# A change to a kernel

A Trainium2 kernel in raw Bass. Each change is traced through the code before it is run; then its result is given, and at the end why.

## The inputs

From the reference program:

~~~python
kernel_name = 'mk_prb_d1_jaxref_r8_ddfff2'
_drawn_inputs = setup_inputs
def setup_inputs(seed: int=0):
    np.random.seed(seed)
    _w = jnp.asarray
    def _L0_attn_setup():
        import jax, jax.numpy as jnp
        import numpy as np
        D_MODEL = 128
        N_HEADS = 16
        HEAD_DIM = D_MODEL // N_HEADS
        ROPE_BASE = 10000.0
        def _rope(q, k):
            S, Dh = (q.shape[1], q.shape[-1])
            inv_freq = 1.0 / ROPE_BASE ** (jnp.arange(0, Dh, 2, dtype=jnp.float32) / Dh)
            t = jnp.arange(S, dtype=jnp.float32)
            freqs = jnp.outer(t, inv_freq)
            emb = jnp.concatenate([freqs, freqs], axis=-1)
            cos = jnp.cos(emb)[None, :, None, :]
            sin = jnp.sin(emb)[None, :, None, :]
            def rotate_half(v):
                v1, v2 = (v[..., :Dh // 2], v[..., Dh // 2:])
                return jnp.concatenate([-v2, v1], axis=-1)
            return (q * cos + rotate_half(q) * sin, k * cos + rotate_half(k) * sin)
        key = jax.random.key(seed)
        ks = jax.random.split(key, 5)
        B, S = (1, 512)
        scale = 1.0 / np.sqrt(D_MODEL)
        x = jax.random.normal(ks[0], (B, S, D_MODEL), dtype=jnp.float32)
        Wq = jax.random.normal(ks[1], (D_MODEL, D_MODEL), dtype=jnp.float32) * scale
        Wk = jax.random.normal(ks[2], (D_MODEL, D_MODEL), dtype=jnp.float32) * scale
        Wv = jax.random.normal(ks[3], (D_MODEL, D_MODEL), dtype=jnp.float32) * scale
        Wo = jax.random.normal(ks[4], (D_MODEL, D_MODEL), dtype=jnp.float32) * scale
        return {'x': x, 'Wq': Wq, 'Wk': Wk, 'Wv': Wv, 'Wo': Wo}
    _L0_attn_in = _L0_attn_setup()
    def _L0_ffn_setup():
        import jax, jax.numpy as jnp
        import numpy as np
        B, N, C, F, E, K = (2, 256, 128, 512, 8, 2)
        key = jax.random.key(seed)
        k = jax.random.split(key, 6)
        xavier1 = float(np.sqrt(6.0 / (C + F)))
        xavier2 = float(np.sqrt(6.0 / (F + C)))
        return {'x': jax.random.normal(k[0], (B, N, C), dtype=jnp.float32), 'router_w': jax.random.normal(k[1], (E, C), dtype=jnp.float32) * 0.01, 'w1': jax.random.uniform(k[2], (E, F, C), dtype=jnp.float32, minval=-xavier1, maxval=xavier1), 'b1': jnp.zeros((E, F), dtype=jnp.float32), 'w2': jax.random.uniform(k[3], (E, C, F), dtype=jnp.float32, minval=-xavier2, maxval=xavier2), 'b2': jnp.zeros((E, C), dtype=jnp.float32)}
    _L0_ffn_in = _L0_ffn_setup()
    _d = {'L0_attn_x': _L0_attn_in['x'], 'L0_attn_Wq': _L0_attn_in['Wq'], 'L0_attn_Wk': _L0_attn_in['Wk'], 'L0_attn_Wv': _L0_attn_in['Wv'], 'L0_attn_Wo': _L0_attn_in['Wo'], 'L0_ffn_router_w': _L0_ffn_in['router_w'], 'L0_ffn_w1': _L0_ffn_in['w1'], 'L0_ffn_b1': _L0_ffn_in['b1'], 'L0_ffn_w2': _L0_ffn_in['w2'], 'L0_ffn_b2': _L0_ffn_in['b2']}
    _x0 = _d['L0_attn_x']
    _d['L0_attn_x'] = jax.random.normal(jax.random.fold_in(jax.random.key(seed), 1), (4, 1024, 128), dtype=_x0.dtype)
    del _x0
    return _d
def setup_inputs(seed=0):
    import zlib
    import numpy as np
    out = dict(_drawn_inputs(seed))
    spreads = {'L0_ffn_b1': (0.0, 0.1), 'L0_ffn_b2': (0.0, 0.1)}
    factors = {}
    for name, (base, spread) in spreads.items():
        noise = np.random.default_rng([zlib.crc32(name.encode()), seed]).standard_normal(out[name].shape)
        drawn = base * np.exp(spread * noise) if base else spread * noise
        out[name] = jnp.asarray(drawn.astype(out[name].dtype))
    for name, factor in factors.items():
        out[name] = (out[name] * factor).astype(out[name].dtype)
    return out
~~~

## The kernel

This version passes the check below. Parts that the changes do not touch are left out, as marked.

~~~python
from contextlib import ExitStack
import concourse.bass as bass
from concourse import mybir
F32 = mybir.dt.float32
BF16 = mybir.dt.bfloat16
I32 = mybir.dt.int32
ACT = mybir.ActivationFunctionType
ALU = mybir.AluOpType
AX_X = mybir.AxisListType.X
P = 128
B, S, C = 4, 1024, 128
T = S // P
NT = B * T
H, DH = 16, 8
HG = 4
G = H // HG
UNITS = B * G
E, F = 8, 512
FC = F // P
HALF = 512
PARTS = 3
KROWS = PARTS * PARTS * DH
KALL = KROWS + 2
SCALE = DH ** -0.5
BIG = 1e30
EPS = 1e-5
SLOTS = 2 * B * S
ROUND = P
TILES = SLOTS // P + E
WIDE = F + FC + F
LAST = UNITS - G
class Steps:
    def __init__(self, eng, sem, base=0):
        self.eng, self.sem, self.base, self.n = eng, sem, base, 0
    def done(self, ins):
        ins.then_inc(self.sem, 1)
        self.n += 1
    def settle(self):
        self.eng.wait_ge(self.sem, self.base + self.n)
def past(n):
    return not (isinstance(n, int) and n == 0)
def more(u, n):
    return not isinstance(u, int) or u + n < UNITS
def all_units(eng, unit, between_first=None, before_last=None):
    for r in range(G):
        unit(r, r)
    if between_first:
        between_first()
    with eng.Fori(1, B - 1) as b:
        for r in range(G):
            unit(b * G + r, r)
    if before_last:
        before_last()
    for r in range(G):
        unit(LAST + r, r)
def all_tiles(eng, tile):
    for r in range(4):
        tile(r, r)
    with eng.Fori(1, TILES // 4 - 1) as i:
        for r in range(4):
            tile(i * 4 + r, r)
    for r in range(4):
        tile(TILES - 4 + r, r)
def more_sequences(b):
    return not isinstance(b, int) or b + 1 < B
def max_items():
    items = [(0, [0, 1, 2, 3], P), (1, [0, 1, 2, 3], 2 * P)]
    items += [(qb, hs, HALF) for qb in (2, 3) for hs in ([0, 1], [2, 3])]
    items += [(qb, [h], 2 * HALF) for qb in range(4, T) for h in range(HG)]
    return items
def attention_steps():
    return [(c, kb, max(0, kb - 4 * c) * P) for c in range(2) for kb in range(4 * c + 4)]
def plan_items(items, steps, first, turn):
    cols = [HG * (HALF - q0) for _, _, q0 in steps]
    ns = len(steps)
# ... lines 76 to 90 left out
def block_program(nc, x, w_projs, router, w_experts, b2, rope_t, consts, out,
                  parts_d, heads_d, slots_in_d, slots_out_d, sums_d):
    ctx = ExitStack()
    with ctx:
        def sb(name, shape, dt=F32):
            return ctx.enter_context(nc.sbuf_tensor(name, shape, dt))
        def psum(name, shape):
            return ctx.enter_context(nc.psum_tensor(name, shape, F32))
        def sem(name):
            return ctx.enter_context(nc.semaphore(name))
        ITEMS, STEPS = max_items(), attention_steps()
        NI, NS = len(ITEMS), len(STEPS)
        MI = NI + 1
        early = sb("early", [P, E * WIDE])
        x_all = early[:, 0:NT * C].rearrange("p (t c) -> p t c", c=C)
        tq, tk, qr, kr = (early[:, NT * C + i * S:NT * C + (i + 1) * S] for i in range(4))
        w_all = early[:]
        xn_all = sb("xn_all", [P, NT, C])
        acc = xn_all
        tiles_s = sb("tiles_s", [P, T, C])
        xn = tiles_s[:]
# ... lines 112 to 116 left out
        qsplit = sb("qsplit", [P, PARTS, S], BF16)
        ksplit = sb("ksplit", [P, PARTS, S], BF16)
# ... lines 119 to 137 left out
        NCONST = 3 * P + E + NT * E + TILES
# ... lines 139 to 148 left out
        eps_s = sb("eps_s", [P, 1])
        table_s = sb("table_s", [P, 2])
        zeros = sb("zeros", [P, C])
        stacks = [sb(f"stack{i}", [P, 2, HG, S], BF16) for i in range(4)]
        qstk = [t[0:KALL, 0, :, :] for t in stacks]
        kstk = [t[0:KALL, 1, :, :] for t in stacks]
        probs = [sb(f"probs{i}", [P, HG, HALF]) for i in range(3)]
        vst = [sb(f"vst{i}", [P, T, HG, 32]) for i in range(2)]
        oraw = [xnT[:, i * HALF:(i + 1) * HALF] for i in range(2)]
        mx = [sb(f"mx{i}", [P, HG, T]) for i in range(2)]
        mneg = [sb(f"mneg{i}", [P, P], BF16) for i in range(2)]
        mrow = [sb(f"mrow{i}", [2 * HG * T, P], BF16) for i in range(2)]
        gT = ksplit[:].rearrange("p a s -> p (a s)").bitcast(F32)[:, 8 * C:10 * C].rearrange(
            "p (a q) -> p a q", q=P)
        xt = [tiles_s[:, i, :] for i in range(4)]
        xtT = [tiles_s[:, 4 + i, :] for i in range(2)]
        w_s = [staged[:, i, :] for i in range(2)]
        hid = [qsplit[:].rearrange("p a s -> p (a s)").bitcast(F32)[:, i * F:(i + 1) * F] for i in range(2)]
        yst = [ksplit[:].rearrange("p a s -> p (a s)").bitcast(F32)[:, i * C:(i + 1) * C] for i in range(4)]
        got = [ksplit[:].rearrange("p a s -> p (a s)").bitcast(F32)[:, (4 + i) * C:(5 + i) * C] for i in range(4)]
        late = [t[:].rearrange("p a h s -> p (a h s)").bitcast(F32) for t in stacks[0:2]]
        heads_s = [late[b // 2][:, (b % 2) * 2 * S:(b % 2) * 2 * S + S] for b in range(B)]
        over_s = [late[b // 2][:, (b % 2) * 2 * S + S:(b % 2 + 1) * 2 * S] for b in range(B)]
        sums_s = tiles_s[:, 0:B, :]
        bank = ctx.enter_context(nc.psum_tensor("bank", [P, 8, HALF], F32))
        pair = [bank[:, 2 * i:2 * i + 2, :].rearrange("p a b -> p (a b)") for i in range(4)]
        st = [bank[:, i, :] for i in range(3)]
        pv = bank[:, 3, :]
        ms = [pair[2], pair[3]]
        names = """w_loaded tab_loaded const_loaded ln_halves ln_stats ln_std ln_rstd xn_ready xn_kept xnT_made xnT_ready q_made qs_made k_made ks_made v_made logits_made v_copied
        logits_copied roped q_first q_rest k_first k_rest q_split k_split q_used qs_used k_used ks_used
        scratch_written zeros_ready slots_zeroed eps_ready table_loaded
# ... lines 181 to 196 left out
        FIRST, TURN = 8, 7
        LEAD = 2
        plan = plan_items(ITEMS, STEPS, FIRST, TURN)
        HALFWAY = (LAST + 1) * MI + sum(ahead == 2 for step in plan for ahead, _ in step)
        def st_of(n):
            return st[n % 3]
        def gather_order(n):
            return n // 4 * 2 + n % 2, n // 2 % 2
        @block.sync
        def _(sp):
            def load_x(b):
                sp.dma_start(x_all[:, b * T:(b + 1) * T, :],
                             x[b * S:(b + 1) * S, :].rearrange("(t p) c -> p t c", p=P)).then_inc(x_loaded[b], 16)
            load_x(0)
            sp.dma_start(const_s[:], consts).then_inc(s["const_loaded"], 16)
            sp.dma_start(w_proj[:], w_projs).then_inc(s["w_loaded"], 16)
            sp.dma_start(w_router[:], router).then_inc(s["w_loaded"], 16)
            load_x(1)
            for n in range(2):
                sp.dma_start(tabs[:, n, :], rope_t[n:n + 1, :, :].broadcast_to([H, DH, S])
                             ).then_inc(s["tab_loaded"], 16)
            for b in range(2, B):
                load_x(b)
            def keep_sequence(b):
                sp.wait_ge(s["xn_ready"], b + 1)
                sp.dma_start(xn_all[:, bass.ds(b * T, T), :], xn).then_inc(s["xn_kept"], 16)
                for n, (ready, tile) in enumerate(((s["q_split"], qsplit), (s["k_split"], ksplit))):
                    sp.wait_ge(ready, b + 1)
                    for a in range(PARTS):
                        sp.dma_start(parts_d[n, bass.ds(b * G, G), :, a, :, :].rearrange("g h d s -> (g h) d s"),
                                     tile[:, a, :]).then_inc(s["scratch_written"], 16)
            def load_stacks(u, r):
                def rows(n, at, part, count):
                    src = parts_d[n, bass.ds(u, 1), :, part:part + count, :, :].rearrange("o h a d s -> (o a d) h s")
                    sp.dma_start((qstk, kstk)[n][r][at * DH:(at + count) * DH, :, :], src).then_inc(stack_loaded[r], 16)
                for turn in range(PARTS):
                    rows(1, turn * PARTS, 0, PARTS)
                    rows(0, turn * PARTS, turn, PARTS - turn)
                    if turn:
                        rows(0, turn * PARTS + PARTS - turn, 0, turn)
            def store_max_rows(u, par):
                sp.wait_ge(s["scores_read"], (u + 1) * MI)
                for n in range(2):
                    sp.dma_start(qstk[par][KROWS + n:KROWS + n + 1, :, :].rearrange("o h (t q) -> o (h t) q", q=P),
                                 mrow[par % 2][n * HG * T:(n + 1) * HG * T, :]).then_inc(mrow_stored[par % 2], 16)
            def store_heads(u, c):
                sp.wait_ge(s["heads_copied"], 2 * u + c + 1)
                for h in range(HG):
                    sp.dma_start(heads_d[bass.ds(u, 1), h, :, c * HALF:(c + 1) * HALF].rearrange("u r q -> (u r) q"),
                                 oraw[c][32 * h:32 * h + DH + 1, :]).then_inc(heads_stored[c], 16)
# ... lines 247 to 270 left out
            def load_sums(b):
                src = heads_d[b * G:(b + 1) * G, :, DH, :].rearrange("g h (k q) -> (g h) k q", q=P)
                sp.dma_start(sums_s[:, b, :], src).then_inc(s["sums_loaded"], 16)
            def spread_sums(b):
                sp.wait_ge(s["sums_inverted"], b + 1)
                sp.dma_start(sums_d[b].rearrange("h (k q) -> (h k) q", q=P), sums_s[:, b, :]
                             ).then_inc(s["sums_stored"], 16)
                sp.wait_ge(s["sums_stored"], 16 * (b + 1))
                sp.dma_start(over_s[b], sums_d[b].unsqueeze(1).broadcast_to([H, DH, S])).then_inc(late_loaded[b], 16)
                sp.dma_start(heads_s[b], heads_d[b * G:(b + 1) * G, :, 0:DH, :].rearrange("g h d s -> (g h) d s")
                             ).then_inc(late_loaded[b], 16)
            def load_acc():
                sp.wait_ge(s["scattered"], 16 * 2 * NT)
                sp.dma_start(acc[:], x.rearrange("(t p) c -> p t c", p=P)).then_inc(s["acc_loaded"], 16)
            def load_tile(j, r):
                sp.dma_start(xt[r], slots_in_d[bass.ds(j * P, P), :]).then_inc(xt_loaded[r], 16)
            def store_tile(j, r):
                sp.wait_ge(s["y_copied"], j + 1)
                sp.dma_start(slots_out_d[bass.ds(j * P, P), :], yst[r]).then_inc(y_stored[r], 16)
            def tile(j, r):
                if past(j):
                    store_tile(j - 1, (r - 1) % 4)
                if not isinstance(j, int) or j + 4 < TILES:
                    sp.wait_ge(s["xT_made"], j + 1)
                    load_tile(j + 4, r)
            def before_tiles():
                load_acc()
                for j in range(4):
                    load_tile(j, j)
            def experts():
                all_tiles(sp, tile)
                store_tile(TILES - 1, (TILES - 1) % 4)
            keep_sequence(0)
            sp.wait_ge(s["consts_ready"], 1)
            sp.wait_ge(s["scratch_written"], 16 * 2 * PARTS)
            for b in range(1, B):
                keep_sequence(b)
                load_stacks(b - 1, b - 1)
            sp.wait_ge(s["zeros_ready"], 1)
            sp.dma_start(slots_in_d.rearrange("(j p) c -> p j c", p=P),
                         zeros[:].unsqueeze(1).broadcast_to([P, TILES, C])).then_inc(s["slots_zeroed"], 16)
            sp.wait_ge(s["scratch_written"], 16 * 2 * PARTS * B)
            store_max_rows(0, 0)
            all_units(sp, unit, before_tiles, experts)
            sp.wait_ge(heads_stored[0], 64 * UNITS)
            sp.wait_ge(heads_stored[1], 64 * UNITS)
            load_sums(B - 1)
# ... lines 318 to 321 left out
                sp.dma_start(out[b * S:(b + 1) * S, :].rearrange("(t p) c -> p t c", p=P),
                             acc[:, b * T:(b + 1) * T, :]).then_inc(s["out_stored"], 16)
            sp.wait_ge(s["out_stored"], 16 * B)
        @block.gpsimd
        def _(pool):
            k = Steps(pool, s["pool_step"])
            pool.memset(eps_s[:], EPS).then_inc(s["eps_ready"], 1)
            pool.memset(zeros[:], 0.0).then_inc(s["zeros_ready"], 1)
            pool.wait_ge(s["zeros_ready"], 1)
            def rests(b):
                for first, rest, r, parts, n in (("q_first", "q_rest", qr, qsplit, 1),
                                                 ("k_first", "k_rest", kr, ksplit, 2)):
                    pool.wait_ge(s["roped"], 2 * b + n)
                    pool.wait_ge(s[first], 2 * b + 1)
                    pool.tensor_tensor(r, r, parts[:, 0, :], ALU.subtract).then_inc(s[rest], 1)
            pool.wait_ge(s["const_loaded"], 16)
            k.done(pool.tensor_copy(ident_b[:], ident))
            k.settle()
            k.done(pool.tensor_copy(mask_b[:], const_s[:, P:2 * P]))
            k.settle()
            k.done(pool.tensor_copy(before_b[:], const_s[:, 2 * P:3 * P]))
            k.settle()
# ... lines 344 to 348 left out
            for i in range(2):
                k.done(pool.memset(mneg[i][:], 0.0))
                k.settle()
            pool.sem_inc(s["consts_ready"], 1)
            for i in range(2):
                k.done(pool.memset(vst[i][:], 0.0))
                k.settle()
                k.done(pool.memset(vst[i][:, :, :, DH:DH + 1], 1.0))
                k.settle()
            with pool.Fori(0, B) as b:
                rests(b)
            pool.wait_ge(s["k_split"], B)
            pool.memset(b2_blk, 0.0).then_inc(s["b2_zeroed"], 1)
            def scatter(n):
                k2, t = divmod(n, NT)
                pool.indirect_dma_start(out=slots_in_d, out_offset=bass.IndirectOffsetOnAxis(
                    ap=slot[:, k2, t:t + 1], axis=0), in_=xn_all[:, t, :], in_offset=None
                    ).then_inc(s["scattered"], 16)
            def gather(n):
                t, k2 = gather_order(n)
                if n >= 4:
                    pool.wait_ge(s["combined"], n - 3)
                pool.indirect_dma_start(out=got[n % 4], out_offset=None, in_=slots_out_d,
                                        in_offset=bass.IndirectOffsetOnAxis(ap=slot[:, k2, t:t + 1], axis=0)
                                        ).then_inc(gathered[n % 4], 16)
            def stage_v(u, par):
                pool.tensor_copy(vst[par][:, :, :, 0:DH],
                                 v_all[:, bass.ds(u, 1), :, :].rearrange("p o t (h d) -> p (o t) h d", d=DH)
                                 ).then_inc(s["v_staged"], 1)
# ... lines 378 to 394 left out
            def before_last():
                for r in range(4):
                    pool.wait_ge(y_stored[r], 16 * TILES // 4)
# ... lines 398 to 400 left out
            pool.wait_ge(s["routed"], 1)
            pool.wait_ge(s["xn_kept"], 16 * B)
            all_units(pool, unit, None, before_last)
        @block.scalar
        def _(act):
            def roots(begin, end):
                act.wait_ge(s["ln_stats"], end)
                t = slice(begin * T, end * T)
                nc.scalar.activation(std[:, t], mean_var[:, t, 1], ACT.Sqrt, bias=eps_s[:]).then_inc(s["ln_std"], 1)
            def turned(b):
                act.wait_ge(s["xnT_made"], b + 1)
                if past(b):
                    act.wait_ge(s["v_made"], b)
                nc.scalar.copy(xnT[:], pair[0]).then_inc(s["xnT_ready"], 1)
            def sequence(b):
                if past(b):
                    act.wait_ge(s["scratch_written"], 16 * 2 * PARTS * b)
                act.wait_ge(s["roped"], 2 * b + 1)
                nc.scalar.copy(qsplit[:, 0, :], qr).then_inc(s["q_first"], 1)
                act.wait_ge(s["roped"], 2 * b + 2)
                nc.scalar.copy(ksplit[:, 0, :], kr).then_inc(s["k_first"], 1)
                act.wait_ge(s["logits_made"], b + 1)
                nc.scalar.copy(logits[:, bass.ds(b * T, T), :],
                               pair[2][:, 0:T * E].rearrange("p (t e) -> p t e", e=E)).then_inc(s["logits_copied"], 1)
                act.wait_ge(s["v_made"], b + 1)
                nc.scalar.copy(v_all[:, bass.ds(b * G, G), :, :].rearrange("p g t e -> p t g e"),
                               pair[1].rearrange("p (t g e) -> p t g e", t=T, g=G)).then_inc(s["v_copied"], 1)
                if more_sequences(b):
                    turned(b + 1)
                act.wait_ge(s["q_rest"], b + 1)
                nc.scalar.copy(qsplit[:, 1, :], qr).then_inc(s["q_first"], 1)
                act.wait_ge(s["k_rest"], b + 1)
                nc.scalar.copy(ksplit[:, 1, :], kr).then_inc(s["k_first"], 1)
            act.wait_ge(s["eps_ready"], 1)
            nc.scalar.activation(table_s[:, 0:1], eps_s[:], ACT.Sqrt).then_inc(s["table_loaded"], 1)
            roots(0, 1)
            roots(1, 2)
            turned(0)
            roots(2, B)
            nc.scalar.activation(table_s[:, 1:2], eps_s[:], ACT.Exp).then_inc(s["table_loaded"], 1)
            sequence(0)
            with act.Fori(1, B - 1) as b:
                sequence(b)
# ... lines 444 to 446 left out
            def unit(u, begin=0, end=NS):
                for n in range(begin, end):
                    c, kb, q0 = STEPS[n]
                    if n >= 3 or past(u):
                        act.wait_ge(s["probs_used"], u * NS + n - 2)
                    for h in range(HG):
                        at = n * HG + h
                        act.wait_ge(s["scoresT_made"], u * (NS * HG) + at + 1)
                        nc.scalar.activation(probs[n % 3][:, h, q0:HALF], st_of(at)[:, 0:HALF - q0], ACT.Exp,
                                             scale=SCALE).then_inc(s["probs_made"], 1)
            def tile_T(j, r):
                act.wait_ge(s["xT_made"], j + 1)
                nc.scalar.copy(xtT[r % 2], ms[r % 2][:, 2 * P:3 * P]).then_inc(s["xT_ready"], 1)
            def stage_w1(j, r):
                e = act.value_load(expert[0:1, bass.ds(j, 1)], min_val=0, max_val=E - 1)
                if not isinstance(j, int) or j >= 2:
                    act.wait_ge(s["h_made"], 2 * (j - 1))
                    act.wait_ge(s["hid_low"], 2 * (j - 1))
                    act.wait_ge(s["hid_high"], 2 * (j - 1))
                    act.sem_inc(s["w1_free"], 1)
                nc.scalar.copy(w_s[r % 2][:, 0:F + FC], early[:, bass.ds(e * WIDE, F + FC)]).then_inc(s["w1_staged"], 1)
            def tile(j, r):
                if not isinstance(j, int) or j + 1 < TILES:
                    stage_w1(j + 1, r + 1)
                if past(j) and not (isinstance(j, int) and j < 2):
                    act.wait_ge(s["y_made"], j - 1)
                act.wait_ge(s["h_made"], 2 * j + 1)
                act.wait_ge(s["w1_staged"], j + 1)
                for f in range(FC // 2):
                    nc.scalar.activation(hid[r % 2][:, f * P:(f + 1) * P], ms[r % 2][:, f * P:(f + 1) * P], ACT.Relu,
                                         bias=w_s[r % 2][:, F + f:F + f + 1]).then_inc(s["hid_low"], 1)
                if not isinstance(j, int) or j + 1 < TILES:
                    tile_T(j + 1, r + 1)
            def experts():
                act.wait_ge(s["experts_loaded"], 16)
                tile_T(0, 0)
                stage_w1(0, 0)
                all_tiles(act, tile)
# ... lines 485 to 493 left out
        def _(dve):
            v = nc.vector
            def row_stats(b):
                dve.wait_ge(x_loaded[b], 16)
                for t in range(b * T, (b + 1) * T):
                    last = v.bn_stats(halves[:, t, :], x_all[:, t, :])
                last.then_inc(s["ln_halves"], 1)
                dve.wait_ge(s["ln_halves"], b + 1)
                for t in range(b * T, (b + 1) * T):
                    last = v.bn_aggr(mean_var[:, t, :], halves[:, t, :])
                last.then_inc(s["ln_stats"], 1)
            def normalise(b):
                dve.wait_ge(s["ln_std"], b + 1 if isinstance(b, int) and b == 0 else 3)
                cols = bass.ds(b * T, T)
                v.reciprocal(rstd[:, cols], std[:, cols]).then_inc(s["ln_rstd"], 1)
                dve.wait_ge(s["ln_rstd"], b + 1)
                if past(b):
                    dve.wait_ge(s["xnT_made"], b)
                    dve.wait_ge(s["xn_kept"], 16 * b)
                for t in range(T):
                    col = bass.ds(b * T + t, 1)
                    last = v.tensor_scalar(xn[:, t, :],
                                           x_all[:, col, :].rearrange("p o c -> p (o c)"),
                                           mean_var[:, col, 0], rstd[:, col], ALU.subtract, ALU.mult)
                last.then_inc(s["xn_ready"], 1)
            def rope(b, made, mades, used, useds, split, ps, pss, t, r):
                dve.wait_ge(s[made], b + 1)
                if past(b):
                    dve.wait_ge(s[split], b)
                v.tensor_tensor(t, ps, cos_s, ALU.mult).then_inc(s[used], 1)
                dve.wait_ge(s[mades], b + 1)
                v.tensor_tensor(r, pss, sin_s, ALU.mult).then_inc(s[useds], 1)
                dve.wait_ge(s[used], b + 1)
                dve.wait_ge(s[useds], b + 1)
                v.tensor_tensor(r, r, t, ALU.add).then_inc(s["roped"], 1)
            def sequence(b):
                rope(b, "q_made", "qs_made", "q_used", "qs_used", "q_split", pair[1], pair[2], tq, qr)
                if more_sequences(b):
                    normalise(b + 1)
                rope(b, "k_made", "ks_made", "k_used", "ks_used", "k_split", pair[3], pair[0], tk, kr)
                for first, rest, split, r, parts in (("q_first", "q_rest", "q_split", qr, qsplit),
                                                     ("k_first", "k_rest", "k_split", kr, ksplit)):
                    dve.wait_ge(s[first], 2 * b + 2)
                    dve.wait_ge(s[rest], b + 1)
                    v.tensor_tensor(parts[:, 2, :], r, parts[:, 1, :], ALU.subtract).then_inc(s[split], 1)
            row_stats(0)
            row_stats(1)
            normalise(0)
            row_stats(2)
            row_stats(3)
            dve.wait_ge(s["tab_loaded"], 16 * 2)
            sequence(0)
            with dve.Fori(1, B - 1) as b:
                sequence(b)
            sequence(B - 1)
            k = Steps(dve, s["rt_step"])
            def wide(t):
                return t.unsqueeze(2).broadcast_to([P, NT, E])
            def step(ins):
                k.done(ins)
                k.settle()
# ... lines 555 to 559 left out
            step(v.reduce_max(r_s[:, 0, :], logits[:], AX_X))
            v.tensor_tensor(m0, logits[:], wide(r_s[:, 0, :]), ALU.subtract).then_inc(s["rt_shifted"], 1)
            dve.wait_ge(s["rt_exped"], 1)
            step(v.reduce_sum(r_s[:, 1, :], m1, AX_X))
            step(v.reciprocal(r_s[:, 0, :], r_s[:, 1, :]))
            step(v.tensor_tensor(m1, m1, wide(r_s[:, 0, :]), ALU.mult))
            for n, one in enumerate((one1, one2)):
# ... lines 567 to 571 left out
                if n == 0:
                    step(v.scalar_tensor_tensor(m1, one, -2.0, m1, ALU.mult, ALU.add))
            flat = "p t e -> p (t e)"
            v.tensor_tensor(chosen_b, one1.rearrange(flat), one2.rearrange(flat), ALU.add
                            ).then_inc(s["chosen_ready"], 1)
            step(v.scalar_tensor_tensor(r_s[:, 0, :], share[:, 0, :], 1e-9, share[:, 1, :], ALU.add, ALU.add))
            step(v.reciprocal(r_s[:, 1, :], r_s[:, 0, :]))
            step(v.tensor_tensor(share[:], share[:], r_s[:, 1, :].unsqueeze(1).broadcast_to([P, 2, NT]), ALU.mult))
            step(v.tensor_tensor(gates[:], one1, wide(share[:, 0, :]), ALU.mult))
            step(v.tensor_tensor(m1, one2, wide(share[:, 1, :]), ALU.mult))
            v.tensor_tensor(gates[:], gates[:], m1, ALU.add).then_inc(s["chosen_ready"], 1)
            total, upto, place, _ = rt2
            et = "p (e t) -> p e t"
            earlier = bank[:, 0, 0:NT * E].rearrange("p (t e) -> p t e", e=E)
            inblock = bank[:, 0, NT * E:2 * NT * E].rearrange("p (t e) -> p e t", e=E)
            dve.wait_ge(s["counted"], 1)
            step(v.tensor_copy(total.rearrange(et, e=E), inblock))
            step(v.tensor_tensor_scan(upto, inner, total, 0.0, ALU.mult, ALU.add))
            count = upto.rearrange(et, e=E)[:, :, NT - 1:NT].rearrange("p e o -> p (e o)")
            step(v.tensor_scalar(r_i[:, 0, :], count, float(ROUND - 1), None, ALU.add))
            bits = ROUND.bit_length() - 1
            step(v.tensor_scalar(r_i[:, 1, :], r_i[:, 0, :], bits, bits, ALU.logical_shift_right,
                                 ALU.logical_shift_left))
            step(v.tensor_copy(r_e[:, 0, :], r_i[:, 1, :]))
            step(v.memset(r_e[:, 3, :], 1.0))
            step(v.tensor_tensor_scan(r_e[:, 1, :], r_e[:, 3, :], r_e[:, 0, :], 0.0, ALU.mult, ALU.add))
            step(v.tensor_tensor(r_e[:, 2, :], r_e[:, 1, :], r_e[:, 0, :], ALU.subtract))
            step(v.tensor_tensor(upto, upto, total, ALU.subtract))
            step(v.tensor_tensor(upto.rearrange(et, e=E), upto.rearrange(et, e=E),
                                 r_e[:, 2, :].unsqueeze(2).broadcast_to([P, E, NT]), ALU.add))
            place = place.rearrange("p (t e) -> p t e", e=E)
            step(v.tensor_tensor(place, earlier, upto.rearrange("p (e t) -> p t e", e=E), ALU.add))
            for n, one in enumerate((one1, one2)):
                step(v.tensor_tensor(m0, one, place, ALU.mult))
                step(v.reduce_sum(r_s[:, n, :], m0, AX_X))
                step(v.tensor_copy(slot[:, n, :], r_s[:, n, :]))
            dve.wait_ge(s["v_made"], B)
            step(v.tensor_tensor(below, r_e[:, 1, :].unsqueeze(1).broadcast_to([P, TILES, E]),
                                 starts.unsqueeze(2).broadcast_to([P, TILES, E]), ALU.is_le))
            step(v.reduce_sum(ends, below, AX_X))
            step(v.tensor_scalar(expert[:], ends, float(E - 1), None, ALU.min))
            dve.wait_ge(s["gT_made"], 1)
            dve.wait_ge(s["scratch_written"], 16 * 2 * PARTS * B)
            v.tensor_copy(gT.rearrange("p a b -> p (a b)"), bank[:, 1, 0:2 * P]).then_inc(s["routed"], 1)
            dve.wait_ge(s["consts_ready"], 1)
            def read_item(u, r, n):
                qb, hs, step = ITEMS[n]
                w = (qb + 1) * P
                at = ms[(r * MI + n) % 2]
                dve.wait_ge(s["scores_made"], u * MI + n + 1)
                src = at[:, 0:w] if len(hs) == 1 else at[:, 0:len(hs) * step].rearrange(
                    "p (h w) -> p h w", w=step)[:, :, 0:w]
                v.reduce_max(mx[r % 2][:, hs[0]:hs[-1] + 1, qb], src, AX_X).then_inc(s["scores_read"], 1)
            def split_max(u, r):
                dve.wait_ge(s["scores_read"], u * MI + NI)
                m = mx[r % 2][:].rearrange("p h t -> p (h t)")
                w = HG * T
                neg = mneg[r % 2]
                v.tensor_scalar(neg[:, 0:w], m, -1.0, None, ALU.mult).then_inc(s["mneg_ready"], 1)
                dve.wait_ge(s["mneg_ready"], 2 * u + 1)
                v.scalar_tensor_tensor(neg[:, w:2 * w], m, -1.0, neg[:, 0:w], ALU.mult, ALU.subtract
                                       ).then_inc(s["mneg_ready"], 1)
            def copy_rows(u, r):
                dve.wait_ge(s["scores_made"], u * MI + MI)
                dve.wait_ge(s["mneg_ready"], 2 * u + 2)
                if not isinstance(u, int) or u >= 2:
                    dve.wait_ge(mrow_stored[r % 2], 16 * u if r % 2 == 0 else 16 * (u - 1))
                src = ms[(r * MI + NI) % 2][0:2 * HG * T, 0:P // 2].bitcast(BF16)
                v.tensor_copy(mrow[r % 2][:], src).then_inc(s["scores_read"], 1)
            def heads_out(u, c):
                dve.wait_ge(s["probs_used"], u * NS + (4, NS)[c])
                if past(u):
                    dve.wait_ge(heads_stored[c], 64 * u)
                v.tensor_copy(oraw[c], pv).then_inc(s["heads_copied"], 1)
# ... lines 646 to 668 left out
            def combine(n):
                t, k2 = gather_order(n)
                dve.wait_ge(gathered[n % 4], 16 * (n // 4 + 1))
                dve.wait_ge(s["acc_loaded"], 16)
                if n >= 2:
                    dve.wait_ge(s["combined"], n - 1)
                v.scalar_tensor_tensor(acc[:, t, :], got[n % 4], share[:, k2, t:t + 1], acc[:, t, :], ALU.mult,
                                       ALU.add).then_inc(s["combined"], 1)
            def invert_sums(b):
                dve.wait_ge(s["sums_loaded"], 16 * (b + 1) if b == B - 1 else 16 * (B - 1))
                v.reciprocal(sums_s[:, b, :], sums_s[:, b, :]).then_inc(s["sums_inverted"], 1)
            def finish_heads(b):
                dve.wait_ge(late_loaded[b], 32)
                v.tensor_tensor(heads_s[b], heads_s[b], over_s[b], ALU.mult).then_inc(s["att_ready"], 1)
            def add_projection(b):
                dve.wait_ge(s["proj_made"], b + 1)
                dve.wait_ge(s["combined"], 2 * T * (b + 1))
                a = acc[:, b * T:(b + 1) * T, :].rearrange("p t c -> p (t c)")
                v.tensor_tensor(a, ms[(UNITS * MI + b) % 2], a, ALU.add).then_inc(s["scores_read"], 1)
            def expert_of(j):
                return dve.value_load(expert[0:1, bass.ds(j, 1)], min_val=0, max_val=E - 1)
            def stage_w2(j, r, e):
                if not isinstance(j, int) or j >= 2:
                    dve.wait_ge(s["y_made"], j - 1)
                    dve.sem_inc(s["w2_free"], 1)
                v.tensor_copy(w_s[r % 2][:, F + FC:WIDE], early[:, bass.ds(e * WIDE + (F + FC), F)]
                              ).then_inc(s["w2_staged"], 1)
            def copy_y(j, r):
                dve.wait_ge(s["y_made"], j + 1)
                if not isinstance(j, int) or j >= 4:
                    dve.wait_ge(y_stored[r % 4], 4 * (j - r % 4))
                v.tensor_copy(yst[r % 4], pv[:, 0:C]).then_inc(s["y_copied"], 1)
            def tile(j, r):
# ... lines 702 to 705 left out
                for f in range(FC // 2, FC):
                    v.tensor_scalar(hid[r % 2][:, f * P:(f + 1) * P],
                                    ms[r % 2][:, HALF + (f - 2) * P:HALF + (f - 1) * P],
                                    w_s[r % 2][:, F + f:F + f + 1], 0.0, ALU.add, ALU.max).then_inc(s["hid_high"], 1)
                following = not isinstance(j, int) or j + 1 < TILES
                if following:
# ... lines 712 to 716 left out
            def experts():
                dve.wait_ge(s["experts_loaded"], 16)
                stage_w2(0, 0, expert_of(0))
                all_tiles(dve, tile)
                copy_y(TILES - 1, (TILES - 1) % 4)
# ... lines 722 to 733 left out
        def _(pe):
# ... lines 735 to 737 left out
            def sequence(b):
                pe.wait_ge(s["xn_ready"], b + 1)
                if past(b):
                    pe.wait_ge(s["ks_used"], b)
                for t in range(T):
                    last = nc.tensor.transpose(pair[0][:, t * P:(t + 1) * P], xn[:, t, :], ident)
                last.then_inc(s["xnT_made"], 1)
                pe.wait_ge(s["xnT_ready"], b + 1)
                for w, ps, made, free in ((0, 1, "q_made", "v_copied"), (1, 2, "qs_made", "logits_copied"),
                                          (2, 3, "k_made", "k_used"), (3, 0, "ks_made", None)):
                    if free and past(b):
                        pe.wait_ge(s[free], b)
                    for c in range(2):
                        last = mm(pair[ps][:, c * HALF:(c + 1) * HALF], w_proj[:, w, :],
                                  xnT[:, c * HALF:(c + 1) * HALF], start=True, stop=True)
                    last.then_inc(s[made], 1)
                pe.wait_ge(s["qs_used"], b + 1)
                for t in range(T):
                    last = mm(pair[2][:, t * E:(t + 1) * E], xnT[:, t * P:(t + 1) * P], w_router[:],
                              start=True, stop=True)
                last.then_inc(s["logits_made"], 1)
                pe.wait_ge(s["q_used"], b + 1)
                for t in range(T):
                    last = mm(pair[1][:, t * C:(t + 1) * C], xnT[:, t * P:(t + 1) * P], w_proj[:, 4, :],
                              start=True, stop=True)
                last.then_inc(s["v_made"], 1)
            sequence(0)
            with pe.Fori(1, B) as b:
                sequence(b)
            pe.wait_ge(s["ks_used"], B)
            pe.wait_ge(s["consts_ready"], 1)
            pe.wait_ge(s["chosen_ready"], 1)
            mm(bank[:, 0, 0:NT * E], before_b[:], chosen_b, start=True, stop=True)
# ... lines 771 to 791 left out
            def turn_max(u, r):
                pe.wait_ge(s["mneg_ready"], 2 * u + 2)
                pe.wait_ge(s["scores_read"], u * MI + NI - 1)
                nc.tensor.transpose(ms[(r * MI + NI) % 2][:, 0:P // 2].bitcast(BF16), mneg[r % 2][:],
                                    ident_b[:]).then_inc(s["scores_made"], 1)
            def score(u, r, n, h):
                c, kb, q0 = STEPS[n]
                at = n * HG + h
                if not (isinstance(u, int) and u * NS * HG + at < 3):
                    pe.wait_ge(s["probs_made"], u * (NS * HG) + at - 2)
                mm(st_of(at)[:, 0:HALF - q0], kstk[r][:, h, kb * P:(kb + 1) * P],
                   qstk[r][:, h, c * HALF + q0:(c + 1) * HALF], start=True, stop=True
                   ).then_inc(s["scoresT_made"], 1)
# ... lines 805 to 837 left out
            LOADS = 3 * PARTS - 1
            def mrow_count(u, r):
                return 16 * (u + 2 - r % 2)
            def stack_count(u, r):
                return (16 * LOADS // 4) * (u - r + 4)
            def hidden(j, r):
                at = ms[r % 2]
                pe.wait_ge(s["xT_ready"], j + 1)
                pe.wait_ge(s["w1_staged"], j + 1)
                for f in range(FC):
                    col = f * P if f < 2 else HALF + (f - 2) * P
                    last = mm(at[:, col:col + P], w_s[r % 2][:, f * P:(f + 1) * P], xtT[r % 2],
                              start=True, stop=True)
                    if f % 2:
                        last.then_inc(s["h_made"], 1)
            def turn_tile(j, r):
                pe.wait_ge(xt_loaded[r % 4], 4 * (j - r % 4) + 16)
                if past(j) and not (isinstance(j, int) and j < 2):
                    pe.wait_ge(s["hid_low"], 2 * (j - 1))
                nc.tensor.transpose(ms[r % 2][:, 2 * P:3 * P], xt[r % 4], ident).then_inc(s["xT_made"], 1)
            def results(j, r):
                pe.wait_ge(s["hid_low"], 2 * (j + 1))
                pe.wait_ge(s["hid_high"], 2 * (j + 1))
                pe.wait_ge(s["w2_staged"], j + 1)
                if past(j):
                    pe.wait_ge(s["y_copied"], j)
                for f in range(FC):
                    last = mm(pv[:, 0:C], hid[r % 2][:, f * P:(f + 1) * P],
                              w_s[r % 2][:, F + FC + f * C:F + FC + (f + 1) * C], start=f == 0, stop=f == FC - 1)
                last.then_inc(s["y_made"], 1)
            def tile(j, r):
                hidden(j, r)
                if not isinstance(j, int) or j + 1 < TILES:
                    turn_tile(j + 1, (r + 1) % 4)
                if past(j):
                    results(j - 1, (r - 1) % 4)
            def experts():
                pe.wait_ge(s["scores_read"], HALFWAY)
                pe.wait_ge(s["heads_copied"], 2 * LAST)
                turn_tile(0, 0)
                all_tiles(pe, tile)
                results(TILES - 1, (TILES - 1) % 4)
                pe.wait_ge(s["y_copied"], TILES)
# ... lines 881 to 896 left out
            pe.wait_ge(s["logits_copied"], B)
            pe.wait_ge(s["k_used"], B)
            pe.wait_ge(s["ks_used"], B)
            pe.wait_ge(s["consts_ready"], 1)
            pe.wait_ge(stack_loaded[0], stack_count(0, 0))
            for n in range(NI):
# ... lines 903 to 914 left out
def kernel(L0_attn_x, L0_attn_Wq, L0_attn_Wk, L0_attn_Wv, L0_attn_Wo, L0_ffn_router_w, L0_ffn_w1, L0_ffn_b1,
# ... lines 916 to 926 left out
    consts = np.concatenate([
        np.eye(P), np.triu(np.full((P, P), -BIG), k=1), np.triu(np.ones((P, P)), k=1),
        np.tile(np.arange(E) - E, (P, 1)), np.tile(np.arange(NT) > 0, (P, E)),
        np.tile(np.arange(TILES) * P, (P, 1))], axis=1).astype(np.float32)
# ... lines 931 to 943 left out
    args = [nc.dram_tensor(f"in_{n}", a.shape, mybir.dt.from_np(a.dtype), kind="ExternalInput").ap()
            for n, a in arrays.items()]
    args.append(nc.dram_tensor("out_0", (B * S, C), F32, kind="ExternalOutput").ap())
    args.append(nc.dram_tensor("parts_d", (2, UNITS, HG, PARTS, DH, S), BF16, kind="Internal").ap())
    args.append(nc.dram_tensor("heads_d", (UNITS, HG, DH + 1, S), F32, kind="Internal").ap())
    args.append(nc.dram_tensor("slots_in_d", (TILES * P, C), F32, kind="Internal").ap())
    args.append(nc.dram_tensor("slots_out_d", (TILES * P, C), F32, kind="Internal").ap())
    args.append(nc.dram_tensor("sums_d", (B, H, S), F32, kind="Internal").ap())
# ... lines 952 to 955 left out
~~~

## The check

Each version is built for the chip and then run in the instruction-level simulator with its race detector on. The run must end, and the outputs must be finite and agree with the reference within bounds. A version can fail by a data race, a semaphore race, a deadlock, NaN or inf, wrong values, a read of memory that it has not written, or a refusal by the build. The simulator fills memory that was never written with NaN and refuses most reads of bytes that still belong to an earlier tile. The race detector takes semaphore waits and drains, with what follows from them, as order. Queue order serves between TensorE's matmuls and transposes, except in the row-tile case below; on another engine it does not order a compute instruction's write after an earlier compute instruction's read, whatever the distance. It also counts as data races, when nothing orders them, two engines on one PSUM bank and 32-partition quadrant, reads included; two matmuls from different row tiles of one tiling mode into one bank and quadrant; and two Pool instructions in which different Q7 cores both read or both write the same 16 partitions, the cores being counted from each operand's start partition. A wait on an engine's compute instruction covers its earlier compute instructions. Most reads of SBUF or PSUM bytes last written under another tensor's name are refused, padding included.

## Change 1, to the kernel above

~~~diff
--- before.py
+++ after.py
@@ -158,8 +158,7 @@
         mx = [sb(f"mx{i}", [P, HG, T]) for i in range(2)]
         mneg = [sb(f"mneg{i}", [P, P], BF16) for i in range(2)]
         mrow = [sb(f"mrow{i}", [2 * HG * T, P], BF16) for i in range(2)]
-        gT = ksplit[:].rearrange("p a s -> p (a s)").bitcast(F32)[:, 8 * C:10 * C].rearrange(
-            "p (a q) -> p a q", q=P)
+        gT = tiles_s[:, 6:8, :]
         xt = [tiles_s[:, i, :] for i in range(4)]
         xtT = [tiles_s[:, 4 + i, :] for i in range(2)]
         w_s = [staged[:, i, :] for i in range(2)]
@@ -217,13 +216,14 @@
                              ).then_inc(s["tab_loaded"], 16)
             for b in range(2, B):
                 load_x(b)
-            def keep_sequence(b):
+            def keep_rows(b):
                 sp.wait_ge(s["xn_ready"], b + 1)
-                sp.dma_start(xn_all[:, bass.ds(b * T, T), :], xn).then_inc(s["xn_kept"], 16)
+                sp.dma_start(xn_all[:, b * T:(b + 1) * T, :], xn).then_inc(s["xn_kept"], 16)
+            def keep_parts(b):
                 for n, (ready, tile) in enumerate(((s["q_split"], qsplit), (s["k_split"], ksplit))):
                     sp.wait_ge(ready, b + 1)
                     for a in range(PARTS):
-                        sp.dma_start(parts_d[n, bass.ds(b * G, G), :, a, :, :].rearrange("g h d s -> (g h) d s"),
+                        sp.dma_start(parts_d[n, b * G:(b + 1) * G, :, a, :, :].rearrange("g h d s -> (g h) d s"),
                                      tile[:, a, :]).then_inc(s["scratch_written"], 16)
             def load_stacks(u, r):
                 def rows(n, at, part, count):
@@ -300,12 +300,16 @@
             def experts():
                 all_tiles(sp, tile)
                 store_tile(TILES - 1, (TILES - 1) % 4)
-            keep_sequence(0)
-            sp.wait_ge(s["consts_ready"], 1)
-            sp.wait_ge(s["scratch_written"], 16 * 2 * PARTS)
-            for b in range(1, B):
-                keep_sequence(b)
-                load_stacks(b - 1, b - 1)
+            keep_rows(0)
+            for b in range(B):
+                if more_sequences(b):
+                    keep_rows(b + 1)
+                keep_parts(b)
+                if b == 1:
+                    sp.wait_ge(s["consts_ready"], 1)
+                    sp.wait_ge(s["scratch_written"], 16 * 2 * PARTS)
+                if b:
+                    load_stacks(b - 1, b - 1)
             sp.wait_ge(s["zeros_ready"], 1)
             sp.dma_start(slots_in_d.rearrange("(j p) c -> p j c", p=P),
                          zeros[:].unsqueeze(1).broadcast_to([P, TILES, C])).then_inc(s["slots_zeroed"], 16)
@@ -328,10 +332,14 @@
             pool.memset(eps_s[:], EPS).then_inc(s["eps_ready"], 1)
             pool.memset(zeros[:], 0.0).then_inc(s["zeros_ready"], 1)
             pool.wait_ge(s["zeros_ready"], 1)
-            def rests(b):
-                for first, rest, r, parts, n in (("q_first", "q_rest", qr, qsplit, 1),
-                                                 ("k_first", "k_rest", kr, ksplit, 2)):
-                    pool.wait_ge(s["roped"], 2 * b + n)
+            def split(b):
+                for n, (used, used2, t, r, first, rest, parts) in enumerate((
+                        ("q_used", "qs_used", tq, qr, "q_first", "q_rest", qsplit),
+                        ("k_used", "ks_used", tk, kr, "k_first", "k_rest", ksplit))):
+                    pool.wait_ge(s[used], b + 1)
+                    pool.wait_ge(s[used2], b + 1)
+                    pool.tensor_tensor(r, r, t, ALU.add).then_inc(s["roped"], 1)
+                    pool.wait_ge(s["roped"], 2 * b + n + 1)
                     pool.wait_ge(s[first], 2 * b + 1)
                     pool.tensor_tensor(r, r, parts[:, 0, :], ALU.subtract).then_inc(s[rest], 1)
             pool.wait_ge(s["const_loaded"], 16)
@@ -356,7 +364,7 @@
                 k.done(pool.memset(vst[i][:, :, :, DH:DH + 1], 1.0))
                 k.settle()
             with pool.Fori(0, B) as b:
-                rests(b)
+                split(b)
             pool.wait_ge(s["k_split"], B)
             pool.memset(b2_blk, 0.0).then_inc(s["b2_zeroed"], 1)
             def scatter(n):
@@ -417,21 +425,20 @@
                     act.wait_ge(s["scratch_written"], 16 * 2 * PARTS * b)
                 act.wait_ge(s["roped"], 2 * b + 1)
                 nc.scalar.copy(qsplit[:, 0, :], qr).then_inc(s["q_first"], 1)
-                act.wait_ge(s["roped"], 2 * b + 2)
-                nc.scalar.copy(ksplit[:, 0, :], kr).then_inc(s["k_first"], 1)
                 act.wait_ge(s["logits_made"], b + 1)
                 nc.scalar.copy(logits[:, bass.ds(b * T, T), :],
                                pair[2][:, 0:T * E].rearrange("p (t e) -> p t e", e=E)).then_inc(s["logits_copied"], 1)
+                act.wait_ge(s["q_rest"], b + 1)
+                nc.scalar.copy(qsplit[:, 1, :], qr).then_inc(s["q_first"], 1)
                 act.wait_ge(s["v_made"], b + 1)
                 nc.scalar.copy(v_all[:, bass.ds(b * G, G), :, :].rearrange("p g t e -> p t g e"),
                                pair[1].rearrange("p (t g e) -> p t g e", t=T, g=G)).then_inc(s["v_copied"], 1)
                 if more_sequences(b):
                     turned(b + 1)
-                act.wait_ge(s["q_rest"], b + 1)
-                nc.scalar.copy(qsplit[:, 1, :], qr).then_inc(s["q_first"], 1)
+                act.wait_ge(s["roped"], 2 * b + 2)
+                nc.scalar.copy(ksplit[:, 0, :], kr).then_inc(s["k_first"], 1)
                 act.wait_ge(s["k_rest"], b + 1)
                 nc.scalar.copy(ksplit[:, 1, :], kr).then_inc(s["k_first"], 1)
-            act.wait_ge(s["eps_ready"], 1)
             nc.scalar.activation(table_s[:, 0:1], eps_s[:], ACT.Sqrt).then_inc(s["table_loaded"], 1)
             roots(0, 1)
             roots(1, 2)
@@ -523,19 +530,23 @@
                 v.tensor_tensor(t, ps, cos_s, ALU.mult).then_inc(s[used], 1)
                 dve.wait_ge(s[mades], b + 1)
                 v.tensor_tensor(r, pss, sin_s, ALU.mult).then_inc(s[useds], 1)
-                dve.wait_ge(s[used], b + 1)
-                dve.wait_ge(s[useds], b + 1)
-                v.tensor_tensor(r, r, t, ALU.add).then_inc(s["roped"], 1)
+            def third(b, first, rest, split, r, parts):
+                dve.wait_ge(s[first], 2 * b + 2)
+                dve.wait_ge(s[rest], b + 1)
+                v.tensor_tensor(parts[:, 2, :], r, parts[:, 1, :], ALU.subtract).then_inc(s[split], 1)
+            def third_q(b):
+                third(b, "q_first", "q_rest", "q_split", qr, qsplit)
+            def third_k(b):
+                third(b, "k_first", "k_rest", "k_split", kr, ksplit)
             def sequence(b):
+                if past(b):
+                    third_q(b - 1)
                 rope(b, "q_made", "qs_made", "q_used", "qs_used", "q_split", pair[1], pair[2], tq, qr)
+                if past(b):
+                    third_k(b - 1)
                 if more_sequences(b):
                     normalise(b + 1)
                 rope(b, "k_made", "ks_made", "k_used", "ks_used", "k_split", pair[3], pair[0], tk, kr)
-                for first, rest, split, r, parts in (("q_first", "q_rest", "q_split", qr, qsplit),
-                                                     ("k_first", "k_rest", "k_split", kr, ksplit)):
-                    dve.wait_ge(s[first], 2 * b + 2)
-                    dve.wait_ge(s[rest], b + 1)
-                    v.tensor_tensor(parts[:, 2, :], r, parts[:, 1, :], ALU.subtract).then_inc(s[split], 1)
             row_stats(0)
             row_stats(1)
             normalise(0)
@@ -580,6 +591,8 @@
             step(v.tensor_tensor(gates[:], one1, wide(share[:, 0, :]), ALU.mult))
             step(v.tensor_tensor(m1, one2, wide(share[:, 1, :]), ALU.mult))
             v.tensor_tensor(gates[:], gates[:], m1, ALU.add).then_inc(s["chosen_ready"], 1)
+            third_q(B - 1)
+            third_k(B - 1)
             total, upto, place, _ = rt2
             et = "p (e t) -> p e t"
             earlier = bank[:, 0, 0:NT * E].rearrange("p (t e) -> p t e", e=E)
@@ -611,7 +624,7 @@
             step(v.reduce_sum(ends, below, AX_X))
             step(v.tensor_scalar(expert[:], ends, float(E - 1), None, ALU.min))
             dve.wait_ge(s["gT_made"], 1)
-            dve.wait_ge(s["scratch_written"], 16 * 2 * PARTS * B)
+            dve.wait_ge(s["xn_kept"], 16 * B)
             v.tensor_copy(gT.rearrange("p a b -> p (a b)"), bank[:, 1, 0:2 * P]).then_inc(s["routed"], 1)
             dve.wait_ge(s["consts_ready"], 1)
             def read_item(u, r, n):
~~~

### Trace

**Step 1. The hunks in order.**
- `gT` moves from `ksplit` columns to `tiles_s[:, 6:8, :]`.
- SP: `keep_sequence` becomes `keep_rows` (`xn_ready`, `xn_kept`, `xn_all`) and `keep_parts` (`q_split`, `k_split`, `scratch_written`, `parts_d`). The start-up loop runs `keep_rows(b + 1)` before `keep_parts(b)`.
- Pool: `rests` becomes `split`, which also does the rope add on `qr`, `kr` from `tq`, `tk`, increments `roped`, and waits on the `used` semaphores.
- ACT: the copies of `sequence` are reordered, and `act.wait_ge(s["eps_ready"], 1)` goes.
- DVE: `rope` loses its add and two waits. The thirds move one sequence later, and the last pair goes after the gates. The wait before the `gT` copy changes from `scratch_written` to `xn_kept`.

**Step 2. `gT` bytes.** The shape is [128, 2, 128], as before. `xt` uses indices 0 to 3, `xtT` 4 and 5, `sums_s` 0 to 3, so 6 and 7 are free after normalisation. Former users are DVE itself (`normalise`), the SP copies to `xn_all`, and PE transposes. `dve.wait_ge(s["xn_kept"], 16 * B)` is 64, all four DMAs. PE's transposes precede `gT_made` on PE, so that wait covers them. The fp32 SBUF destination is legal. The new home is sound.

**Step 3. Does dropping the `scratch_written` wait on DVE expose `yst` in `ksplit`?** `copy_y` waits `y_made`. That comes from PE after `xt_loaded`, whose DMA SP issues in `before_tiles`, after `sp.wait_ge(s["scratch_written"], 16 * 2 * PARTS * B)` = 384. The chain orders the parts DMAs before the first `yst` write. `hid` on ACT and DVE follows `h_made`, the same chain. Gathers start after `y_stored` in `before_last`. No exposure appears.

**Step 4. Q path, b = 0.** DVE writes `tq` (`q_used` 1), then `qr` (`qs_used` 1). Pool waits for both at 1, adds, and `roped` = 1. Pool then waits `roped` 1 and `q_first` 1 (ACT copied `qr` to part 0), subtracts, and `q_rest` = 1. ACT waits `q_rest` 1, copies part 1, and `q_first` = 2. `third_q(0)` waits `q_first` 2 and `q_rest` 1. Pool's operands are all SBUF, and both of its instructions use the same partitions core by core, with a semaphore wait between them. Every read of `qr` follows its write.

**Step 5. K path, b = 0.** `n` is 1, so Pool waits `roped` 2. ACT's copy waits `roped` 2·0 + 2 = 2. For b = 2 the values are 5 and 6, reached by Pool's add order. In `rope(b)` the write of `tq` must follow Pool's read of it: `dve.wait_ge(s[split], b)` is met by `third_q(b - 1)`, which waited `q_rest` b, later on Pool than that add. ACT's reads of `qr` are covered by `q_first` 2b. K is the same through `k_split`.

**Step 6. Deadlock question for SP.** b = 0: `keep_rows(1)` needs `xn_ready` 2, from `normalise(1)` in DVE `sequence(0)`, which needs `xnT_made` 1 and `xn_kept` 16 from `keep_rows(0)`. `keep_parts(0)` needs `q_split` 1 and `k_split` 1 from DVE `sequence(1)`. `third_k(0)` stands after Q rope of sequence 1, which needs `q_made` 2, hence `xnT_ready` 2 from ACT `turned(1)`, hence `v_made` 1. None of those waits on `scratch_written`. ACT `sequence(1)` waits 96, delivered by `keep_parts(0)`. `third_k(0)` needs ACT's `k_first` 2, which lies in ACT `sequence(0)`. No cycle.

**Step 7. Middle and last trips.** b = 2: `keep_rows(3)` needs `xn_ready` 4 from `normalise(3)` in DVE `sequence(2)`, after `third_k(1)`. It waits `xn_kept` 48, given by `keep_rows(2)`, issued before `keep_parts(1)`. ACT `sequence(3)` needs 288 and hence `k_split` 3, from `third_k(2)` in DVE `sequence(3)`. That point follows `q_made` 4, whose needs (`turned(3)`, `v_copied` 3) lie in ACT `sequence(2)`. Last: `third_q(3)` follows routing, which needs `rt_exped`. The line that increments it is left out, but ACT `sequence(3)` needs no third of sequence 3. Where the routing temporaries `m0`, `m1`, `one1` live is left out, so their aliasing with `qr` or the splits cannot be judged.

**Step 8. `scratch_written` as a mixed count.** At b = 1 SP issues `keep_parts(1)` before waiting 96 for `load_stacks(0, 0)`. Could increments of sequence 1 fill the count? `keep_parts(1)` starts after `q_split` 2, which needs `q_first` 4, from ACT `sequence(1)`, which began with `scratch_written` ≥ 96. Only the six DMAs of sequence 0 existed then, so 96 means all six landed, and the order reaches SP by `q_split`. `load_stacks` with u = 0, 1, 2 reads sequence 0 only. The same gate protects `qsplit` and `ksplit` from overwriting before their DMAs finish.

**Step 9. ACT reordering and PSUM.** `logits_copied` precedes the wait on `q_rest`; Pool's route to `q_rest` needs only DVE and `q_first`. `v_copied` now comes after the second Q copy; PE reuses `pair[1]` only after `v_copied` b. The adds leaving DVE touch no PSUM. The PSUM gates `q_used`, `qs_used`, `k_used`, `ks_used` are still incremented by the PSUM-reading instructions.

**Step 10. The removed `eps_ready` wait.** The writer is `pool.memset(eps_s[:], EPS).then_inc(s["eps_ready"], 1)` on Pool. ACT's first instruction is now `nc.scalar.activation(table_s[:, 0:1], eps_s[:], ACT.Sqrt)`. Every line of the scalar block before it is a function definition, so nothing has been waited on. Does any other semaphore carry Pool's memset to ACT? For that first activation, none can. The Trainium skill's architecture overview says engines run in parallel with their own instruction streams and synchronise only through semaphores, so the read may precede the write.

**Step 11. The following uses.** `roots(0, 1)` reads `eps_s` as a bias after `ln_stats` 1. DVE reached that through `x_loaded[0]`, a load SP issues with no Pool wait, and `ln_halves`. Pool appears nowhere in the chain. So `eps_s` is unordered with Pool's memset here too. In time the memset likely finishes before these, but the first activation starts at the same moment as the memset and may see unwritten NaN bytes.

**Step 12. Weighing.** Splits, stacks, `gT` and the SP order close on printed lines. The fault is the lost wait: a Pool write and an ACT read of `eps_s` that no semaphore orders, on every schedule. The race detector is expected to report it at the start of the kernel. A refused read of memory that it has not written is the next possibility. The forecast is a data race.

Verdict before the run: it fails with a data race (chance of passing: 4 in 100).

### Result

The version failed with a data race.

~~~text
RaceCondition: Single-core race (core 0)
READ(eps_s) without proper synchronization with prior op WRITE(eps_s) which is Pool instruction #5, but this READ is only synchronized with Pool instructions through #4.
Prior Instruction I-799 :  PL Memset out=[dt.float32@eps_s_set:[[1, 128], [1, 1]]] mode=Const constant=925353388  update:S[eps_ready]++1
Current Instruction I-1802 : ACT Activation out=[dt.float32@table_s_set:[[2, 128], [1, 1]]] in=[dt.float32@eps_s_set:[[1, 128], [1, 1]], 0, 1, 0] func=ActivationFunctionType.Sqrt  update:S[table_loaded]++1
~~~

## Trying a fix

Step 10 found this fault. The message's WRITE(eps_s) is its Pool memset, I-799, Pool instruction #5, and the READ is its ACT Sqrt activation into table_s, I-1802, synchronized with Pool only through #4. A repair can supply ACT's wait on eps_ready before that read.

~~~diff
--- before.py
+++ after.py
@@ -440,4 +440,5 @@
                 act.wait_ge(s["k_rest"], b + 1)
                 nc.scalar.copy(ksplit[:, 1, :], kr).then_inc(s["k_first"], 1)
+            act.wait_ge(s["eps_ready"], 1)
             nc.scalar.activation(table_s[:, 0:1], eps_s[:], ACT.Sqrt).then_inc(s["table_loaded"], 1)
             roots(0, 1)
~~~

The memset increments eps_ready to 1, and ACT waits for 1 before its first read, so the later reads in roots and the Exp warm-up are ordered as well. Pool reaches the memset without waiting on ACT, so no cycle arises. The remaining risk is a second fault in the rest of change 1, such as the moved thirds against left-out routing temporaries; the printed lines show none. Chance of passing: 84 in 100.

The patched version passed the check.

The pass bears out the cause: with the memset on Pool ordered before the first ScalarE read of `eps_s`, the check reports no race (the patched version was not run on a chip). The patch cures the fault. It takes back one line of the change, so the first activation again waits for that memset; the rest of the change stays. The moved thirds, add and `gT` passed together, and no run tested them alone.

## Why change 1 failed

The deciding rule is in the check's text, which takes semaphore waits as order, and in the Trainium skill's architecture overview: engines have separate instruction streams and synchronise only through semaphores. In the kernel before the change, `act.wait_ge(s["eps_ready"], 1)` stood ahead of every ScalarE read of `eps_s`.

On a chip the order is missing too. The reported read fills only `table_s`, which no printed line reads back. `roots(0, 1)` takes `eps_s` as bias through a chain without Pool, so a late memset would give wrong deviations. The loads and statistics before it make that unlikely in time, but no line forbids it (not run).

The trace in hindsight. The forecast of the data race was right. Steps 10 and 11 decided it and hold: the first activation and `roots(0, 1)` both lacked a path from Pool. Recounted: `scratch_written` 96, 288 and 384, `xn_kept` 64, `roped` 5 and 6, `q_first` 4 all agree with the code. Step 7 left open where the routing temporaries live, and step 2 took the place of `gT_made` on TensorE from left-out lines; the patched version, which keeps both moves, settles them for the check. Step 12 went too far in saying that the splits and `gT` close on printed lines: both rest on those left-out lines. Step 11's relative timing of memset and reads was a guess that no run shows.

To carry over. When a change removes a wait, find every pair of accesses that the wait ordered, here a constant's writer on one engine and its readers on another, and check that some other wait or drain, with what follows from it, still orders each pair.
